# A change to a kernel

A Trainium2 kernel in Tile for eight cores. Each change is traced through the code before it is run; then its result is given, and at the end why.

## The inputs

From the reference program:

~~~python
kernel_name = 'mk_prb_d1_jaxref_r8_56cd9b'
~~~

The reference program's inputs, by name, type and shape, before any split over the cores:

~~~text
L0_attn_query: bfloat16 [16, 512, 128]
L0_attn_W_qkv: bfloat16 [384, 128]
L0_attn_b_qkv: bfloat16 [384]
L0_attn_W_out: bfloat16 [128, 128]
L0_attn_b_out: bfloat16 [128]
L0_attn_quantum_weights: bfloat16 [4, 8, 8]
L0_attn_photonic_phases: bfloat16 [16, 128]
L0_attn_entanglement_gates: bfloat16 [3, 8, 4]
L0_attn_superposition_logits: bfloat16 [4]
L0_ffn_Wg: bfloat16 [128, 8]
L0_ffn_W1: bfloat16 [8, 128, 512]
L0_ffn_b1: bfloat16 [8, 512]
L0_ffn_W2: bfloat16 [8, 512, 128]
L0_ffn_b2: bfloat16 [8, 128]
~~~

## The kernel

This version passes the check below.

~~~python
import math
import concourse.bass as bass
import concourse.tile as tile
from concourse import mybir
from concourse.libnrt import PhysicalAddress, get_dma_mask_from_physical, logical_to_physical_core_id
from concourse.masks import make_identity
F32 = mybir.dt.float32
BF16 = mybir.dt.bfloat16
U16 = mybir.dt.uint16
I32 = mybir.dt.int32
AF = mybir.ActivationFunctionType
OP = mybir.AluOpType
AX = mybir.AxisListType
PI = math.pi
def input_shard_spec():
    return {"L0_attn_query": (("core_a", "core_b", "hbm"), None, None)}
def kernel(tc: tile.TileContext, ins: dict, outs: list) -> None:
    nc = tc.nc
    v, s, g, t, sy = nc.vector, nc.scalar, nc.gpsimd, nc.tensor, nc.sync
    ins = {k: h[:] for k, h in ins.items()}
    x = ins["L0_attn_query"].flatten_outer_dims()
    out = outs[0][:].flatten_outer_dims()
    with (
        tc.tile_pool(name="con", bufs=1) as con,
        tc.tile_pool(name="wk", bufs=2) as wk,
        tc.tile_pool(name="hp", bufs=2, space=bass.MemoryType.PSUM) as hp,
        tc.tile_pool(name="fp", bufs=2, space=bass.MemoryType.PSUM) as fp,
        tc.tile_pool(name="ap", bufs=4, space=bass.MemoryType.PSUM) as ap,
    ):
        def C(shape, dt, name, tag=None):
            return con.tile(shape, dt, name=name, tag=tag or name)
        idf = C([128, 128], F32, "idf")
        make_identity(nc, idf[:])
        idb = C([128, 128], BF16, "idb")
        v.tensor_copy(idb[:], idf[:])
        xr = C([128, 8, 128], BF16, "xr")
        xv = x.rearrange("(r q) c -> r q c", q=8)
        for k in range(4):
            (sy if k % 2 == 0 else s).dma_start(out=xr[k * 32:k * 32 + 32], in_=xv[k * 32:k * 32 + 32])
        gt = C([128, 3, 8, 4], BF16, "gt")
        sy.dma_start(out=gt[:].rearrange("p a b c -> p (a b c)"),
                     in_=ins["L0_attn_entanglement_gates"].rearrange("a b c -> (a b c)").partition_broadcast(128))
        qwt = C([128, 4, 64], BF16, "qwt")
        sy.dma_start(out=qwt[:].rearrange("p a b -> p (a b)"),
                     in_=ins["L0_attn_quantum_weights"].rearrange("a b c -> (a b c)").partition_broadcast(128))
        ph = C([128, 1], BF16, "ph")
        pp = ins["L0_attn_photonic_phases"]
        sy.dma_start(out=ph[:], in_=bass.AP(pp.tensor, pp.offset, [[0, 8], [129, 16], [1, 1]]))
        wqkv = C([128, 3, 128], BF16, "wqkv")
        sy.dma_start(out=wqkv[:], in_=ins["L0_attn_W_qkv"].rearrange("(k p) c -> p k c", p=128))
        bq = C([1, 384], BF16, "bq")
        sy.dma_start(out=bq[:], in_=ins["L0_attn_b_qkv"].unsqueeze(0))
        wg16 = C([128, 8], BF16, "wg16")
        sy.dma_start(out=wg16[:], in_=ins["L0_ffn_Wg"])
        b1 = C([8, 512], BF16, "b1")
        sy.dma_start(out=b1[:], in_=ins["L0_ffn_b1"])
        b2 = C([64, 128], BF16, "b2")
        b2i = ins["L0_ffn_b2"]
        sy.dma_start(out=b2[:], in_=bass.AP(b2i.tensor, b2i.offset, [[128, 8], [0, 8], [1, 128]]))
        sl = C([128, 4], BF16, "sl")
        sy.dma_start(out=sl[:], in_=ins["L0_attn_superposition_logits"].partition_broadcast(128))
        wout = C([128, 128], BF16, "wout")
        sy.dma_start(out=wout[:], in_=ins["L0_attn_W_out"])
        bo = C([1, 128], BF16, "bo")
        sy.dma_start(out=bo[:], in_=ins["L0_attn_b_out"].unsqueeze(0))
        w1 = C([128, 8, 512], BF16, "w1")
        w1d = ins["L0_ffn_W1"].rearrange("e c h -> c e h")
        w2 = C([128, 8, 4, 128], BF16, "w2")
        w2d = ins["L0_ffn_W2"].rearrange("e (p b) c -> p e b c", b=4)
        for e in range(0, 8, 2):
            sy.dma_start(out=w1[:, e:e + 2, :], in_=w1d[:, e:e + 2, :])
            sy.dma_start(out=w2[:, e:e + 2], in_=w2d[:, e:e + 2])
        z0 = C([128, 1], F32, "z0")
        v.memset(z0[:], 0.0)
        z1 = C([128, 1], F32, "z1")
        s.activation(z1[:], z0[:], AF.Sqrt)
        eps = C([128, 1], F32, "eps")
        v.memset(eps[:], 1e-5)
        ones = C([1, 128], BF16, "ones")
        g.memset(ones[:], 1.0)
        mg = C([128, 4], F32, "mg")
        v.tensor_reduce(out=mg[:], in_=idf[:].rearrange("p (a g d) -> p g a d", a=2, g=4), axis=AX.XY, op=OP.add)
        mq = C([128, 8], F32, "mq")
        v.tensor_reduce(out=mq[:], in_=idf[:].rearrange("p (h q j) -> p q h j", h=2, q=8), axis=AX.XY, op=OP.add)
        md = C([128, 8], F32, "md")
        v.tensor_reduce(out=md[:], in_=idf[:].rearrange("p (q d) -> p q d", q=8), axis=AX.X, op=OP.add)
        def rsqrt(dst, a, n, its=2):
            yy = wk.tile([128, n], F32, name="yy", tag="yy%d" % n, bufs=1)
            v.tensor_scalar(dst.bitcast(I32), a.bitcast(I32), 1, None, OP.logical_shift_right)
            v.tensor_scalar(dst.bitcast(I32), dst.bitcast(I32), -1.0, 1597463007.0, OP.mult, OP.add)
            for _ in range(its):
                v.tensor_tensor(yy[:], dst, dst, OP.mult)
                v.scalar_tensor_tensor(yy[:], yy[:], -0.5, a, OP.mult, OP.mult)
                v.scalar_tensor_tensor(dst, yy[:], 1.5, dst, OP.add, OP.mult)
        st = C([128, 8, 6], F32, "st")
        mv = C([128, 8, 2], F32, "mv")
        for b in range(8):
            v.bn_stats(st[:, b, :], xr[:, b, :])
        for b in range(8):
            v.bn_aggr(mv[:, b, :], st[:, b, :])
        rstd = C([128, 8], F32, "rstd")
        ve = C([128, 8], F32, "ve")
        s.activation(ve[:], mv[:, :, 1], AF.Sqrt, bias=eps[:])
        v.reciprocal(rstd[:], ve[:])
        nmr = C([128, 8], F32, "nmr")
        v.scalar_tensor_tensor(nmr[:], mv[:, :, 0], -1.0, rstd[:], OP.mult, OP.mult)
        xn = C([128, 8, 128], F32, "xn")
        for b in range(8):
            if b % 2 == 0:
                v.tensor_scalar(xn[:, b, :], xr[:, b, :], mv[:, b, 0:1], rstd[:, b:b + 1], OP.subtract, OP.mult)
            else:
                lni = s.activation(xn[:, b, :], xr[:, b, :], AF.Identity, bias=nmr[:, b:b + 1], scale=rstd[:, b:b + 1])
        wqkT = C([128, 256], BF16, "wqkT")
        wvT = C([128, 128], F32, "wvT")
        wps = ap.tile([128, 3, 128], BF16, name="wps", tag="a")
        for k in range(3):
            t.transpose(wps[:, k, :], wqkv[:, k, :], idb[:])
        s.copy(wqkT[:], wps[:, 0:2, :].rearrange("p a b -> p (a b)"))
        s.copy(wvT[:], wps[:, 2, :])
        wg = C([128, 8], F32, "wg")
        v.tensor_copy(wg[:], wg16[:])
        b1p = hp.tile([128, 4, 8], BF16, name="b1p", tag="h")
        b1r = b1[:].rearrange("e (p b) -> e b p", b=4)
        for hb in range(4):
            t.transpose(b1p[:, hb, :], b1r[:, hb, :], idb[0:8, 0:8])
        b1t = C([128, 4, 8], F32, "b1t")
        v.tensor_copy(b1t[:], b1p[:])
        mk = C([64, 8], F32, "mk")
        v.tensor_reduce(out=mk[:], in_=idf[0:64, 0:64].rearrange("p (e q) -> p q e", e=8), axis=AX.X, op=OP.add)
        xT32 = C([128, 1024], F32, "xT32")
        xT16 = C([128, 1024], BF16, "xT16")
        xg32 = xT32[:].rearrange("c (p g) -> c g p", g=8)
        xg16 = xT16[:].rearrange("c (p g) -> c g p", g=8)
        for hh in range(2):
            xp = ap.tile([128, 4, 128], F32, name="xp", tag="a")
            for b in range(4):
                t.transpose(xp[:, b, :], xn[:, hh * 4 + b, :], idf[:])
            xci = s.copy(xT16[:, hh * 512:hh * 512 + 512], xp[:].rearrange("p a b -> p (a b)"))
            v.tensor_copy(xT32[:, hh * 512:hh * 512 + 512], xp[:].rearrange("p a b -> p (a b)"))
        ang = C([128, 91], F32, "ang")
        phf = C([128, 1], F32, "phf")
        v.tensor_copy(phf[:], ph[:])
        hp2 = C([128, 3, 7], F32, "hp2")
        v.tensor_scalar_mul(hp2[:], gt[:, :, 0:7, 1], 0.5)
        ht2 = C([128, 3, 7], F32, "ht2")
        v.tensor_scalar_mul(ht2[:], gt[:, :, 0:7, 0], 0.5)
        dl = C([128, 2, 6], F32, "dl")
        v.tensor_tensor(dl[:], hp2[:, 0:2, 1:7], hp2[:, 1:3, 0:6], OP.subtract)
        for c in range(2):
            ph_c = -c * PI / 2
            v.tensor_scalar(ang[:, c * 7:c * 7 + 7], hp2[:, 0, :], -1.0, ph_c, OP.mult, OP.add)
            a7 = ang[:, 14:18].rearrange("p (k c) -> p k c", c=2)
            v.tensor_scalar(a7[:, :, c], hp2[:, 1:3, 6], -1.0, ph_c, OP.mult, OP.add)
            v.memset(ang[:, 18 + c:19 + c], ph_c)
            ad = ang[:, 20:44].rearrange("p (k c h) -> p k c h", k=2, c=2)
            v.tensor_scalar_add(ad[:, :, c, :], dl[:], ph_c)
            al = ang[:, 44:86].rearrange("p (c k i) -> p c k i", c=2, k=3)
            v.tensor_scalar_add(al[:, c], ht2[:], -(1 - 2 * c) * PI / 4)
        v.tensor_scalar(ang[:, 0:20], ang[:, 0:20], phf[:], None, OP.add)
        v.tensor_scalar_mul(ang[:, 86:87], phf[:], 2.0)
        v.tensor_scalar_add(ang[:, 87:91], qwt[:, :, 0], -PI / 2)
        rr = C([128, 91], F32, "rr")
        v.tensor_scalar_add(ang[:], ang[:], PI / 2)
        MG = 12582912.0
        v.tensor_scalar(rr[:], ang[:], 1.0 / (2 * PI), MG, OP.mult, OP.add)
        v.tensor_scalar_add(rr[:], rr[:], -MG)
        v.scalar_tensor_tensor(ang[:], rr[:], -2 * PI, ang[:], OP.mult, OP.add)
        PIF = 3.1415925
        v.tensor_scalar(ang[:], ang[:], PIF, -PIF, OP.min, OP.max)
        T = C([128, 91], F32, "T")
        with tc.issue_after(xci.ins):
            sin = s.activation(T[:], ang[:], AF.Sin)
        lam = C([128, 2, 3, 7], F32, "lam")
        v.tensor_scalar(lam[:].rearrange("p a b c -> p (a b c)"), T[:, 44:86], math.sqrt(2.0), -1.0, OP.mult, OP.add)
        le0 = C([128, 2, 7], F32, "le0")
        v.tensor_tensor(le0[:], lam[:, :, 0, :], T[:, 0:14].rearrange("p (c i) -> p c i", c=2), OP.mult)
        Td = T[:, 20:44].rearrange("p (k c h) -> p k c h", k=2, c=2)
        nsd = C([128, 2, 6], F32, "nsd")
        v.tensor_scalar_mul(nsd[:], Td[:, :, 1, :], -1.0)
        kap = C([128, 4], F32, "kap")
        v.tensor_tensor(kap[:], T[:, 87:91], T[:, 87:91], OP.mult)
        v.tensor_scalar(kap[:], kap[:], -0.0225, 0.0625, OP.mult, OP.add)
        lc = C([128, 4, 6], F32, "lc")
        for j, (c, co) in enumerate(((0, Td[:, 0, 0]), (1, Td[:, 0, 1]), (0, nsd[:, 0]), (1, Td[:, 0, 0]))):
            v.tensor_tensor(lc[:, j], co, lam[:, c, 1, 0:6], OP.mult)
        l7 = C([128, 2], F32, "l7")
        v.tensor_tensor(l7[:], lam[:, :, 1, 6], T[:, 14:16], OP.mult)
        dg = C([128, 46, 128], BF16, "dg", "qbd")
        def diag(h):
            cols = [Td[:, 0, 0, h:h + 1], Td[:, 0, 1, h:h + 1], nsd[:, 0, h:h + 1]] + [lc[:, j, h:h + 1] for j in range(4)]
            for j, col in enumerate(cols):
                g.tensor_scalar(dg[:, j * 6 + h, :], idb[:], col, 1.0, OP.mult, OP.mult)
        for h in range(5):
            diag(h)
        P2 = C([128, 2, 64], BF16, "P2")
        for c in range(2):
            v.tensor_tensor(P2[:, c], idb[:, 0:64], idb[:, 64:128], OP.add)
        cf = C([128, 27, 2], F32, "cf")
        v.tensor_copy(cf[:, 0:6, :].rearrange("p h c -> p c h"), Td[:, 1])
        v.tensor_copy(cf[:, 6:12, 0], nsd[:, 1])
        v.tensor_copy(cf[:, 6:12, 1], Td[:, 1, 0])
        v.tensor_copy(cf[:, 12:14, :], T[:, 16:20].rearrange("p (k c) -> p k c", c=2))
        for m in (0, 6):
            v.tensor_tensor(cf[:, 14 + m:20 + m, :].rearrange("p h c -> p c h"), cf[:, m:m + 6, :].rearrange("p h c -> p c h"),
                            lam[:, :, 2, 0:6], OP.mult)
        v.tensor_tensor(cf[:, 26, :], cf[:, 12, :], lam[:, :, 2, 6], OP.mult)
        rt = C([128, 27, 128], BF16, "rt", "D9")
        rt4 = rt[:].rearrange("p m (c x) -> p m c x", c=2)
        def regroup(eng, m0, m1):
            eng.tensor_tensor(rt4[:, m0:m1], P2[:].unsqueeze(1).to_broadcast([128, m1 - m0, 2, 64]),
                              cf[:, m0:m1, :].unsqueeze(3).to_broadcast([128, m1 - m0, 2, 64]), OP.mult)
        swp = C([128, 128], BF16, "swp")
        v.tensor_copy(swp[:, 0:64], idb[:, 64:128])
        v.tensor_scalar_mul(swp[:, 64:128], idb[:, 0:64], -1.0)
        qk16 = C([128, 16, 8, 16], BF16, "qk16", "Q4")
        sq = C([128, 8, 256], F32, "sq", "S16")
        ss = C([128, 8, 16], F32, "ss")
        nr = C([128, 8, 16], F32, "nr")
        pjs = []
        for pr in range(4):
            pj = ap.tile([128, 2, 256], F32, name="pj", tag="a")
            pjs.append(pj)
            t.matmul(pj[:], ones[:], bq[:, 0:256].unsqueeze(1).to_broadcast([1, 2, 256]), start=True, stop=False)
            for bb in range(2):
                ssm = t.matmul(pj[:, bb, :], xg16[:, pr * 2 + bb], wqkT[:], start=False, stop=(bb == 1))
            s.activation(sq[:, pr * 2:pr * 2 + 2, :], pj[:], AF.Square)
            ssr = v.tensor_reduce(out=ss[:, pr * 2:pr * 2 + 2, :],
                            in_=sq[:, pr * 2:pr * 2 + 2, :].rearrange("p b (h d) -> p b h d", d=16), axis=AX.X, op=OP.add)
        tmp = C([128, 8, 1024], BF16, "tmp")
        gate, last, pe_gate = [sin], [sin], [ssm]
        def experts():
            def second(n, e, hT):
                fo = fp.tile([128, 512], F32, name="fo", tag="f")
                for hb in range(4):
                    t.matmul(fo[:], w2[:, e, hb, :], hT[:, hb, :], start=(hb == 0), stop=(hb == 3))
                v.tensor_tensor(tmp[:, e, n * 512:n * 512 + 512], fo[:], cwB[:, e, n * 512:n * 512 + 512], OP.mult)
            prev = None
            for n in range(2):
                for e in range(8):
                    w1r = w1[:, e, :].rearrange("c (p b) -> c b p", b=4)
                    hT = wk.tile([128, 4, 512], BF16, name="hT", bufs=3)
                    with tc.issue_after(gate[0].ins), tc.issue_after(pe_gate[0].ins):
                        for hb in range(4):
                            hps = hp.tile([128, 512], F32, name="hps", tag="h")
                            t.matmul(hps[:], w1r[:, hb, :], xT16[:, n * 512:n * 512 + 512], start=True, stop=True)
                            last[0] = s.activation(hT[:, hb, :], hps[:], AF.Gelu, bias=b1t[:, hb, e:e + 1])
                    if prev:
                        second(*prev)
                    prev = (n, e, hT)
                    yield
            second(*prev)
        ffn = experts()
        def pump(n=1):
            for _ in range(n):
                next(ffn, None)
        pump()
        gps = fp.tile([128, 8, 8], F32, name="gps", tag="f")
        for q in range(8):
            t.matmul(gps[:, q, :], xT32[:, q * 128:q * 128 + 128], wg[:], start=True, stop=True)
        vn = C([128, 8, 128], F32, "vn")
        sqv = C([128, 8, 128], F32, "sqv")
        ssv = C([128, 8, 8], F32, "ssv")
        nrv = C([128, 8, 8], F32, "nrv")
        def project_v(hh):
            pv = fp.tile([128, 4, 128], F32, name="pv", tag="f")
            t.matmul(pv[:], ones[:], bq[:, 256:384].unsqueeze(1).to_broadcast([1, 4, 128]), start=True, stop=False)
            for b in range(4):
                t.matmul(pv[:, b, :], xg32[:, hh * 4 + b], wvT[:], start=False, stop=(b == 3))
            s.copy(vn[:, hh * 4:hh * 4 + 4, :], pv[:])
            s.activation(sqv[:, hh * 4:hh * 4 + 4, :], pv[:], AF.Square)
        project_v(0)
        ssf = ss[:].rearrange("p a b -> p (a b)")
        v.tensor_scalar_max(ssf, ssf, 1e-24)
        rsqrt(nr[:].rearrange("p a b -> p (a b)"), ssf, 128)
        for pr in range(4):
            qkm = v.tensor_tensor(qk16[:, :, pr * 2:pr * 2 + 2, :].rearrange("p h b d -> p b h d"),
                            pjs[pr][:].rearrange("p b (h d) -> p b h d", d=16),
                            nr[:, pr * 2:pr * 2 + 2, :].unsqueeze(3).to_broadcast([128, 2, 16, 16]), OP.mult)
        X = C([128, 8, 2, 128], BF16, "X", "xn")
        X2 = C([128, 7, 256], BF16, "X2")
        for hh in range(2):
            xp2 = ap.tile([128, 4, 2, 128], BF16, name="xp2", tag="a")
            for h4 in range(4):
                h = hh * 4 + h4
                for w in range(2):
                    xpi = t.transpose(xp2[:, h4, w, :], qk16[:, w * 8 + h].rearrange("p g d -> p (g d)"), idb[:])
            xi = v.tensor_copy(X[:, hh * 4:hh * 4 + 4], xp2[:])
            n = 4 - hh
            x2i = s.activation(X2[:, hh * 4:hh * 4 + n, :], xp2[:, 0:n].rearrange("p a b c -> p a (b c)"), AF.Square)
        gate[0], pe_gate[0] = x2i, xpi
        with tc.issue_after(xi.ins):
            gs = C([128, 8, 8], F32, "gs")
            v.tensor_copy(gs[:], gps[:])
            m1 = C([128, 8], F32, "m1")
            m2 = C([128, 8], F32, "m2")
            v.tensor_reduce(out=m1[:], in_=gs[:], axis=AX.X, op=OP.max)
            eq = C([128, 8, 8], F32, "eq")
            v.tensor_tensor(eq[:], gs[:], m1[:].unsqueeze(2).to_broadcast([128, 8, 8]), OP.is_equal)
            v.scalar_tensor_tensor(gs[:], eq[:], -1e30, gs[:], OP.mult, OP.add)
            v.tensor_reduce(out=m2[:], in_=gs[:], axis=AX.X, op=OP.max)
            eq2 = C([128, 8, 8], F32, "eq2")
            v.tensor_tensor(eq2[:], gs[:], m2[:].unsqueeze(2).to_broadcast([128, 8, 8]), OP.is_equal)
            v.tensor_tensor(m1[:], m1[:], m2[:], OP.subtract)
            s.activation(m1[:], m1[:], AF.Tanh, scale=0.5)
            v.tensor_scalar(m1[:], m1[:], 0.5, 0.5, OP.mult, OP.add)
            v.tensor_scalar(m2[:], m1[:], -1.0, 1.0, OP.mult, OP.add)
            cw = C([128, 8, 8], F32, "cw")
            cwq = cw[:].rearrange("p e q -> p q e")
            v.tensor_tensor(eq[:], eq[:], m1[:].unsqueeze(2).to_broadcast([128, 8, 8]), OP.mult)
            v.tensor_tensor(eq2[:], eq2[:], m2[:].unsqueeze(2).to_broadcast([128, 8, 8]), OP.mult)
            cwi = v.tensor_tensor(cwq, eq[:], eq2[:], OP.add)
            cwp = fp.tile([64, 128], F32, name="cwp", tag="f")
            t.transpose(cwp[:], cw[:].rearrange("p e q -> p (e q)"), idf[:])
            cwT = C([64, 128], BF16, "cwT")
            s.copy(cwT[:], cwp[:])
            cwd = tc.dram_tile([64, 128], BF16, name="cwd")
            sy.dma_start(out=cwd[:, :], in_=cwT[:])
            cwB = C([128, 8, 1024], BF16, "cwB", "S16")
            for e in range(0, 8, 2):
                sy.dma_start(out=cwB[:, e:e + 2].rearrange("p e m -> p (e m)"),
                             in_=cwd[e * 8:e * 8 + 16, :].rearrange("a b -> (a b)").partition_broadcast(128))
        with tc.issue_after(xpi.ins), tc.issue_after(x2i.ins):
            project_v(1)
        pump(2)
        Y3 = C([128, 3, 2, 8, 128], BF16, "Y3")
        Xf = X[:].rearrange("p h w q -> p h (w q)")
        groups = ((0, 4), (4, 7))
        def group_tiles(name, n):
            return [wk.tile([128, n, h1 - h0, 256], BF16, name="%s%d" % (name, gi), bufs=1) for gi, (h0, h1) in enumerate(groups)]
        F = group_tiles("F", 2)
        Y = wk.tile([128, 2, 7, 256], BF16, name="Y")
        for gi, (h0, h1) in enumerate(groups):
            for c in range(2):
                for i in range(h0, h1):
                    fi = (v, g)[c].tensor_scalar(F[gi][:, c, i - h0, :], X2[:, i, :], le0[:, c, i:i + 1],
                                            T[:, c * 7 + i:c * 7 + i + 1], OP.mult, OP.add)
            for c in range(2):
                y0i = v.tensor_tensor(Y[:, c, h0:h1], F[gi][:, c], Xf[:, h0 + 1:h1 + 1, :], OP.mult)
        with tc.issue_after(y0i.ins):
            for hh in range(2):
                v.tensor_reduce(out=ssv[:, hh * 4:hh * 4 + 4, :],
                                in_=sqv[:, hh * 4:hh * 4 + 4, :].rearrange("p b (h d) -> p b h d", d=16), axis=AX.X, op=OP.add)
            ssvf = ssv[:].rearrange("p a b -> p (a b)")
            v.tensor_scalar_max(ssvf, ssvf, 1e-24)
            rsqrt(nrv[:].rearrange("p a b -> p (a b)"), ssvf, 64)
        sg = C([128, 8, 16], F32, "sg")
        vs = C([128, 8, 8, 16], BF16, "vs")
        with tc.issue_after(fi.ins):
            diag(5)
            for c in range(2):
                g.tensor_scalar(dg[:, 42 + c, :], idb[:], T[:, 14 + c:15 + c], 1.0, OP.mult, OP.mult)
                g.tensor_scalar(dg[:, 44 + c, :], idb[:], l7[:, c:c + 1], 1.0, OP.mult, OP.mult)
            regroup(g, 0, 27)
        for k in range(2):
            S2 = group_tiles("S2", 2)
            F = group_tiles("F", 2)
            ct = group_tiles("ct", 1)
            for gi, h0, h1 in ((0, 0, 2), (0, 2, 4), (1, 4, 7)):
                o = gi * 4
                s.activation(S2[gi][:, :, h0 - o:h1 - o, :].rearrange("p c h n -> p c (h n)"),
                             Y[:, :, h0:h1, :].rearrange("p c h n -> p c (h n)"), AF.Square)
                cth = ct[gi][:, 0, h0 - o:h1 - o]
                v.tensor_tensor(cth, S2[gi][:, 0, h0 - o:h1 - o], S2[gi][:, 1, h0 - o:h1 - o], OP.add)
                n = min(h1, 6) - h0
                for c in range(2):
                    v.tensor_tensor(F[gi][:, c, h0 - o:h0 - o + n], cth[:, 0:n], Y[:, c, h0 + 1:h0 + n + 1, :], OP.mult)
                if h1 == 7:
                    v.tensor_tensor(F[gi][:, 0, 2, :], cth[:, 2], Xf[:, 7, :], OP.mult)
            if k == 1:
                for hh in range(2):
                    b4 = slice(hh * 4, hh * 4 + 4)
                    with tc.issue_after(fi.ins):
                        g.tensor_tensor(vn[:, b4].rearrange("p b (h d) -> p b h d", d=16),
                                        vn[:, b4].rearrange("p b (h d) -> p b h d", d=16),
                                        nrv[:, b4].unsqueeze(3).to_broadcast([128, 4, 8, 16]), OP.mult)
                    v.tensor_reduce(out=sg[:, b4], in_=vn[:, b4].rearrange("p b (h d) -> p b d h", d=16), axis=AX.X, op=OP.add)
                    v.tensor_scalar(sg[:, b4], sg[:, b4], 0.0, 2.0, OP.is_ge, OP.mult)
                    v.tensor_scalar_add(sg[:, b4], sg[:, b4], -1.0)
                    g.tensor_tensor(vs[:, :, b4].rearrange("p h g d -> p g h d"),
                                    vn[:, b4].rearrange("p g (h d) -> p g h d", d=16),
                                    sg[:, b4].unsqueeze(2).to_broadcast([128, 4, 8, 16]), OP.mult)
            Yn = wk.tile([128, 2, 7, 256], BF16, name="Y") if k == 0 else None
            pump()
            if k == 0:
                for h in range(7):
                    z = ap.tile([128, 2, 256], F32, name="z", tag="a")
                    for c in range(2):
                        if h == 6:
                            mm = [(42 + c, Xf[:, 7, :]), (44 + c, F[1][:, 0, 2, :])]
                        else:
                            Fh = F[h // 4][:, :, h % 4, :]
                            mm = [(c * 6 + h, Y[:, 0, h + 1, :]), ((12, 0)[c] + h, Y[:, 1, h + 1, :]),
                                  (18 + c * 6 + h, Fh[:, 0]), (30 + c * 6 + h, Fh[:, 1])]
                        for j, (m, rhs) in enumerate(mm):
                            t.matmul(z[:, c, :], dg[:, m, :], rhs, start=(j == 0), stop=(j == len(mm) - 1))
                    (v.tensor_copy, s.copy)[h % 2](Yn[:, :, h, :], z[:])
                qbd = C([128, 2, 4, 8, 128], BF16, "qbd")
            else:
                def transpose_v():
                    VL = C([128, 8, 2, 8, 8], BF16, "VL")
                    vp = ap.tile([128, 8, 128], BF16, name="vp", tag="a")
                    for h in range(8):
                        t.transpose(vp[:, h, :], vs[:, h].rearrange("p g d -> p (g d)"), idb[:])
                    vpr = vp[:].rearrange("p j (q x hf) -> p hf x q j", q=8, hf=2)
                    for hf in range(2):
                        s.copy(VL[:, :, hf], vpr[:, hf])
                    VT = C([128, 8, 128], BF16, "VT", "Q4")
                    vp2 = ap.tile([128, 8, 128], BF16, name="vp2", tag="a")
                    for k in range(8):
                        t.transpose(vp2[:, k, :], VL[:, k].rearrange("p a b c -> p (a b c)"), idb[:])
                    v.tensor_copy(VT[:], vp2[:])
                    Vb = C([128, 64, 8, 16], BF16, "Vb")
                    for q in range(8):
                        g.tensor_scalar(Vb[:, :, q, :], VT[:].rearrange("p a (b d) -> p (a b) d", d=16), mq[:, q:q + 1], 1.0,
                                        OP.mult, OP.mult)
                    return Vb
                for h0 in (0, 2, 4, 6):
                    gi, o = h0 // 4, h0 % 4
                    zs = [ap.tile([128, 2, 2, 128], F32, name="z", tag="a") for gh in range(2)]
                    for i in range(2):
                        h = h0 + i
                        if h == 7:
                            mm = [(13, Xf[:, 7, :])]
                        elif h == 6:
                            mm = [(12, Xf[:, 7, :]), (26, F[gi][:, 0, 2, :])]
                        else:
                            mm = [(c * 6 + h, Y[:, c, h + 1, :]) for c in range(2)]
                            mm += [(14 + c * 6 + h, F[gi][:, c, o + i, :]) for c in range(2)]
                        for j, (m, rhs) in enumerate(mm):
                            for gh in range(2):
                                lo = slice(gh * 64, gh * 64 + 64)
                                t.matmul(zs[gh][:, i].rearrange("p w q -> p (w q)"), rt[lo, m, :], rhs[lo],
                                         start=(j == 0), stop=(j == len(mm) - 1))
                    for gh in range(2):
                        (s.copy, v.tensor_copy)[gh](Y3[:, 0:2, gh, h0:h0 + 2, :].rearrange("p w h q -> p h w q"), zs[gh][:])
                    if h0 == 4:
                        Vb = transpose_v()
                    if o == 2:
                        hs = slice(h0 - 2, h0 + 2)
                        for gh in range(2):
                            kp = ap.tile([128, 512], F32, name="kp", tag="a")
                            t.matmul(kp[:], swp[:], Y3[:, 1, gh, hs, :], start=True, stop=True)
                            s.copy(Y3[:, 2, gh, hs, :], kp[:].rearrange("p (h q) -> p h q", h=4))
                        for g4 in (3, 0, 1, 2):
                            if g4 == 3 and h0 == 2:
                                g.tensor_scalar(qbd[:, :, g4, hs], Y3[:, 0, :, hs, :], mg[:, g4:g4 + 1], 1.0, OP.mult, OP.mult)
                            else:
                                v.tensor_scalar(qbd[:, :, g4, hs], Y3[:, 0, :, hs, :], mg[:, g4:g4 + 1], None, OP.mult)
            Y = Yn
            if k == 1:
                pump(2)
        wor = C([128, 8, 128], BF16, "wor")
        wor8 = C([128, 8, 8, 16], BF16, "wor8")
        v.tensor_copy(wor8[:], wout[:].rearrange("o (i d) -> o i d", d=16).unsqueeze(2).to_broadcast([128, 8, 8, 16]))
        for hh in range(2):
            wops = ap.tile([128, 4, 128], F32, name="wops", tag="a")
            for i4 in range(4):
                i = hh * 4 + i4
                t.matmul(wops[:, i4, :], wor8[:, i].rearrange("o q d -> o (q d)"), idb[:], start=True, stop=True)
            v.tensor_scalar(wor[:, hh * 4:hh * 4 + 4], wops[:], T[:, 86:87], None, OP.mult)
        slm = C([128, 1], F32, "slm")
        v.tensor_reduce(out=slm[:], in_=sl[:], axis=AX.X, op=OP.max)
        sup = C([128, 4], F32, "sup")
        v.tensor_scalar(sup[:], sl[:], slm[:], None, OP.subtract)
        e6 = C([128, 4], F32, "e6")
        sm = C([128, 1], F32, "sm")
        e12 = C([128, 1], F32, "e12")
        v.memset(e12[:], 1e-12)
        def soft(sb, after):
            sqs = sqss[sb]
            A = wk.tile([128, 32, 8], F32, name="A", bufs=2)
            sqv = sqs[:].rearrange("p g a b c -> p (g a) b c")
            v.tensor_tensor(A[:], sqv[:, :, 0, :], sqv[:, :, 1, :], OP.add)
            mx = wk.tile([128, 32], F32, name="mx", bufs=2)
            v.tensor_reduce(out=mx[:], in_=A[:], axis=AX.X, op=OP.max)
            v.tensor_tensor(A[:], A[:], mx[:].unsqueeze(2).to_broadcast([128, 32, 8]), OP.subtract)
            E_ = wk.tile([128, 4, 32, 8], F32, name="E_", tag="Y")
            Z = wk.tile([128, 128], F32, name="Z", bufs=2)
            with tc.issue_after(after.ins):
                for c in range(4):
                    ei = s.activation(E_[:, c], A[:], AF.Exp, scale=kap[:, c:c + 1])
            Ev = E_[:].rearrange("p c n j -> p (c n) j")
            v.tensor_reduce(out=Z[:], in_=Ev, axis=AX.X, op=OP.add)
            v.reciprocal(Z[:], Z[:])
            evi = v.tensor_tensor(Ev, Ev, Z[:].unsqueeze(2).to_broadcast([128, 128, 8]), OP.mult)
            if sb == 0:
                with tc.issue_after(ei.ins):
                    ei = s.activation(sup[:], sup[:], AF.Exp)
                    with tc.issue_after(evi.ins):
                        v.tensor_reduce(out=sm[:], in_=sup[:], axis=AX.X, op=OP.add)
                        v.reciprocal(sm[:], sm[:])
                        v.tensor_scalar(sup[:], sup[:], sm[:], None, OP.mult)
                        v.tensor_scalar_mul(e6[:], sup[:], 1e-6)
            return Ev, ei
        def root(Ev, after):
            w16 = wk.tile([128, 4, 2, 128], BF16, name="w16", bufs=2)
            with tc.issue_after(after.ins):
                r = s.activation(w16[:].rearrange("p a b c -> p (a b c)"), Ev.rearrange("p a b -> p (a b)"), AF.Sqrt, bias=e12[:])
            w16s.append(w16)
            return r
        sqss, w16s = [], []
        for sb in range(2):
            sqs = C([128, 2, 16, 2, 8], F32, "sqs%d" % sb, ("X2", "sqv")[sb])
            sqss.append(sqs)
            sps = [ap.tile([128, 16, 16], F32, name="sp%d" % gh, tag="a") for gh in range(2)]
            for col in range(16):
                if col == 0:
                    pump()
                hf, q = col // 8, col % 8
                for gh in range(2):
                    for tt in range(4):
                        p = q * 16 + sb * 8 + tt * 2 + hf
                        sl_ = t.matmul(sps[gh][tt * 32:tt * 32 + 32, col, :], qbd[:, gh, :, :, p].rearrange("p a b -> p (a b)"),
                                       Y3[:, 1:3, gh, :, p], start=True, stop=True)
            for gh in range(2):
                sqa = s.activation(sqs[:, gh].rearrange("p a b c -> p (a b c)"), sps[gh][:].rearrange("p a b -> p (a b)"), AF.Square)
        Ev0, ei = soft(0, sqa)
        Ev1, ei = soft(1, ei)
        r0 = root(Ev0, ei)
        gate[0] = root(Ev1, r0)
        wob = C([128, 8, 8, 128], BF16, "wob", "qbd")
        for q in range(8):
            g.tensor_scalar(wob[:, :, q, :], wor[:], md[:, q:q + 1], 1.0, OP.mult, OP.mult)
        b2x = C([64, 8, 128], BF16, "b2x")
        for q in range(8):
            g.tensor_scalar(b2x[:, q], b2[:], mk[:, q:q + 1], 1.0, OP.mult, OP.mult)
        am = C([128, 4, 2, 512], BF16, "am", "D9")
        for sb in range(2):
            w16 = w16s[sb]
            wT = C([128, 4, 2, 128], BF16, "wT%d" % sb, ("xn", "vn")[sb])
            wp = ap.tile([128, 4, 2, 128], BF16, name="wp", tag="a")
            for c in range(4):
                for gh in range(2):
                    t.transpose(wp[:, c, gh, :], w16[:, c, gh, :], idb[:])
                v.tensor_scalar(wT[:, c], wp[:, c], sup[:, c:c + 1], None, OP.mult)
            Wb = wk.tile([128, 4, 4, 2, 64], BF16, name="Wb", tag=("F0", "S20")[sb], bufs=1)
            for th in range(2):
                wvs = [ap.tile([128, 4, 2, 8, 8], F32, name="wv%d" % hf, tag="a") for hf in range(2)]
                for t2 in range(2):
                    for gg in range(8):
                        for hf in range(2):
                            lo = hf * 64
                            tt = th * 2 + t2
                            o = tt * 32 + (gg % 4) * 8
                            t.matmul(wvs[hf][:, :, t2, gg, :],
                                     Vb[lo:lo + 64, (sb * 4 + tt) * 8 + gg].rearrange("p a b -> p (a b)"),
                                     wT[lo:lo + 64, :, gg // 4, o:o + 8], start=True, stop=True)
                for hf in range(2):
                    s.copy(Wb[:, :, th * 2:th * 2 + 2, hf, :], wvs[hf][:].rearrange("p c t g i -> p c t (g i)"))
            Wi = Wb[:].rearrange("p c t f u -> p c (t f u)").bitcast(U16)
            amb = am[:, :, sb]
            ami = amb.bitcast(U16)
            v.tensor_scalar(ami, Wi, 0x7FFF, None, OP.bitwise_and)
            v.tensor_scalar(Wi, Wi, 0x8000, None, OP.bitwise_and)
            for c in range(4):
                v.tensor_scalar(amb[:, c], amb[:, c], e6[:, c:c + 1], sup[:, c:c + 1], OP.max, OP.min)
            v.tensor_tensor(ami, ami, Wi, OP.bitwise_or)
            v.tensor_tensor(amb[:, 0:2], amb[:, 0:2], amb[:, 2:4], OP.add)
            v.tensor_tensor(amb[:, 0], amb[:, 0], amb[:, 1], OP.add)
        outr = out.rearrange("(k r q) c -> r k q c", k=8, q=8)
        yo = [C([128, 512], BF16, "yo%d" % n) for n in range(2)]
        ev = [C([128, 8, 512], BF16, "ev%d" % n, ("Vb", "Y3")[n]) for n in range(2)]
        with tc.collective(replica_groups=[list(range(8))], shared_outs=[e_[:] for e_ in ev], sems=2) as cc:
            ms = am[:, 0].rearrange("p s (r i) -> p (s r) i", i=8)
            def begin(n):
                yp = ap.tile([128, 4, 128], F32, name="yp", tag="a")
                t.matmul(yp[:], ones[:], bo[:].unsqueeze(1).to_broadcast([1, 4, 128]), start=True, stop=False)
                t.matmul(yp[:], cwT[:], b2x[:, n * 4:n * 4 + 4], start=False, stop=False)
                t.matmul(yp[:], idb[:], xr[:, n * 4:n * 4 + 4, :], start=False, stop=False)
                return yp
            def add(yp, n, e, stop=False):
                for q4 in range(4):
                    m = (n * 4 + q4) * 128
                    t.matmul(yp[:, q4, :], tmp[:, e, m:m + 128], idb[:], start=False, stop=(stop and q4 == 3))
            def attend(yp, n, stop=False):
                for i in range(8):
                    t.matmul(yp[:], ms[:, :, i], wob[:, i, n * 4:n * 4 + 4, :], start=False, stop=(stop and i == 7))
            yp = begin(0)
            for e in range(8):
                add(yp, 0, e)
            attend(yp, 0, True)
            v.tensor_copy(yo[0][:], yp[:].rearrange("p q c -> p (q c)"))
            yp = begin(1)
            for _ in ffn:
                pass
            for e in range(7):
                add(yp, 1, e)
            attend(yp, 1)
            add(yp, 1, 7, True)
            v.tensor_copy(yo[1][:], yp[:].rearrange("p q c -> p (q c)"))
            for arm in tc.SwitchCoreId([mybir.EngineType.Pool, mybir.EngineType.SP]):
                rank = arm.logical % 8
                root = PhysicalAddress.from_phys(logical_to_physical_core_id(arm.logical - rank, arm.node_id_4) % 128,
                                                 node_id=arm.node_id_4)
                for n in range(2):
                    cc.remote_dma(ev[n][:, rank, :], yo[n][:], remote_sem=cc.sems[n], pid=root.pnc, routing_id=root.rid,
                                  dma_engine_mask=get_dma_mask_from_physical(arm.pa.phys, root.phys))
                if rank == 0:
                    for n in range(2):
                        peers = [PhysicalAddress.from_phys(logical_to_physical_core_id(arm.logical + r, arm.node_id_4) % 128,
                                                           node_id=arm.node_id_4) for r in range(8)]
                        inc = sum(get_dma_mask_from_physical(p.phys, root.phys).bit_count() for p in peers)
                        cc.wait_inc(cc.sems[n], inc, acquire=[ev[n][:]])
                        sy.dma_start(out=outr[:, :, n * 4:n * 4 + 4, :], in_=ev[n][:].rearrange("r k (q c) -> r k q c", q=4))
~~~

## The check

Each version is built for the chip and then run in the instruction-level simulator with its race detector on. The run must end, and the outputs must be finite and agree with the reference within bounds. A version can fail by a data race, a semaphore race, a deadlock, NaN or inf, wrong values, a read of memory that it has not written, or a refusal by the build. The simulator fills memory that was never written with NaN and refuses most reads of bytes that still belong to an earlier tile. Tile gives a tile its slot at its first write; tiles of one tag take their slots in the order in which the code first writes them, while other ready work may be reordered; a deadlock over slots is found when the kernel is built. The race detector takes semaphore waits and drains, with what follows from them, as order. Queue order serves between TensorE's matmuls and transposes, except in the row-tile case below; on another engine it does not order a compute instruction's write after an earlier compute instruction's read, whatever the distance. It also counts as data races, when nothing orders them, two engines on one PSUM bank and 32-partition quadrant, reads included; two matmuls from different row tiles of one tiling mode into one bank and quadrant; and two Pool instructions in which different Q7 cores both read or both write the same 16 partitions, the cores being counted from each operand's start partition. A wait on an engine's compute instruction covers its earlier compute instructions. Most reads of SBUF or PSUM bytes last written under another tensor's name are refused, padding included.

## Change 1, to the kernel above

~~~diff
--- before.py
+++ after.py
@@ -82,8 +82,8 @@
         v.tensor_reduce(out=mg[:], in_=idf[:].rearrange("p (a g d) -> p g a d", a=2, g=4), axis=AX.XY, op=OP.add)
         mq = C([128, 8], F32, "mq")
         v.tensor_reduce(out=mq[:], in_=idf[:].rearrange("p (h q j) -> p q h j", h=2, q=8), axis=AX.XY, op=OP.add)
-        md = C([128, 8], F32, "md")
-        v.tensor_reduce(out=md[:], in_=idf[:].rearrange("p (q d) -> p q d", q=8), axis=AX.X, op=OP.add)
+        md = C([128, 2], F32, "md")
+        v.tensor_reduce(out=md[:], in_=idf[:].rearrange("p (a b d) -> p b a d", a=4, b=2), axis=AX.XY, op=OP.add)
         def rsqrt(dst, a, n, its=2):
             yy = wk.tile([128, n], F32, name="yy", tag="yy%d" % n, bufs=1)
             v.tensor_scalar(dst.bitcast(I32), a.bitcast(I32), 1, None, OP.logical_shift_right)
@@ -464,8 +464,8 @@
         v.tensor_scalar(sup[:], sl[:], slm[:], None, OP.subtract)
         e6 = C([128, 4], F32, "e6")
         sm = C([128, 1], F32, "sm")
-        e12 = C([128, 1], F32, "e12")
-        v.memset(e12[:], 1e-12)
+        sup2 = C([128, 4], F32, "sup2")
+        e12 = C([128, 4], F32, "e12")
         def soft(sb, after):
             sqs = sqss[sb]
             A = wk.tile([128, 32, 8], F32, name="A", bufs=2)
@@ -486,19 +486,22 @@
             if sb == 0:
                 with tc.issue_after(ei.ins):
                     ei = s.activation(sup[:], sup[:], AF.Exp)
-                    with tc.issue_after(evi.ins):
-                        v.tensor_reduce(out=sm[:], in_=sup[:], axis=AX.X, op=OP.add)
-                        v.reciprocal(sm[:], sm[:])
-                        v.tensor_scalar(sup[:], sup[:], sm[:], None, OP.mult)
-                        v.tensor_scalar_mul(e6[:], sup[:], 1e-6)
+                    v.tensor_reduce(out=sm[:], in_=sup[:], axis=AX.X, op=OP.add)
+                    v.reciprocal(sm[:], sm[:])
+                    v.tensor_scalar(sup[:], sup[:], sm[:], None, OP.mult)
+                    v.tensor_scalar_mul(e6[:], sup[:], 1e-6)
+                    v.tensor_tensor(sup2[:], sup[:], sup[:], OP.mult)
+                    v.tensor_scalar_mul(e12[:], sup2[:], 1e-12)
             return Ev, ei
         def root(Ev, after):
             w16 = wk.tile([128, 4, 2, 128], BF16, name="w16", bufs=2)
             with tc.issue_after(after.ins):
-                r = s.activation(w16[:].rearrange("p a b c -> p (a b c)"), Ev.rearrange("p a b -> p (a b)"), AF.Sqrt, bias=e12[:])
+                for c in range(4):
+                    r = s.activation(w16[:, c].rearrange("p b c -> p (b c)"), Ev[:, c * 32:c * 32 + 32].rearrange("p a b -> p (a b)"),
+                                     AF.Sqrt, bias=e12[:, c:c + 1], scale=sup2[:, c:c + 1])
             w16s.append(w16)
             return r
-        sqss, w16s = [], []
+        sqss, sqas, w16s = [], [], []
         for sb in range(2):
             sqs = C([128, 2, 16, 2, 8], F32, "sqs%d" % sb, ("X2", "sqv")[sb])
             sqss.append(sqs)
@@ -514,12 +517,13 @@
                                        Y3[:, 1:3, gh, :, p], start=True, stop=True)
             for gh in range(2):
                 sqa = s.activation(sqs[:, gh].rearrange("p a b c -> p (a b c)"), sps[gh][:].rearrange("p a b -> p (a b)"), AF.Square)
-        Ev0, ei = soft(0, sqa)
+            sqas.append(sqa)
+        Ev0, ei = soft(0, sqas[0])
         Ev1, ei = soft(1, ei)
         r0 = root(Ev0, ei)
         gate[0] = root(Ev1, r0)
-        wob = C([128, 8, 8, 128], BF16, "wob", "qbd")
-        for q in range(8):
+        wob = C([128, 8, 2, 128], BF16, "wob", "qbd")
+        for q in range(2):
             g.tensor_scalar(wob[:, :, q, :], wor[:], md[:, q:q + 1], 1.0, OP.mult, OP.mult)
         b2x = C([64, 8, 128], BF16, "b2x")
         for q in range(8):
@@ -532,7 +536,8 @@
             for c in range(4):
                 for gh in range(2):
                     t.transpose(wp[:, c, gh, :], w16[:, c, gh, :], idb[:])
-                v.tensor_scalar(wT[:, c], wp[:, c], sup[:, c:c + 1], None, OP.mult)
+            v.tensor_copy(wT[:, :, 0], wp[:, :, 0])
+            s.copy(wT[:, :, 1], wp[:, :, 1])
             Wb = wk.tile([128, 4, 4, 2, 64], BF16, name="Wb", tag=("F0", "S20")[sb], bufs=1)
             for th in range(2):
                 wvs = [ap.tile([128, 4, 2, 8, 8], F32, name="wv%d" % hf, tag="a") for hf in range(2)]
@@ -562,32 +567,44 @@
         ev = [C([128, 8, 512], BF16, "ev%d" % n, ("Vb", "Y3")[n]) for n in range(2)]
         with tc.collective(replica_groups=[list(range(8))], shared_outs=[e_[:] for e_ in ev], sems=2) as cc:
             ms = am[:, 0].rearrange("p s (r i) -> p (s r) i", i=8)
-            def begin(n):
-                yp = ap.tile([128, 4, 128], F32, name="yp", tag="a")
-                t.matmul(yp[:], ones[:], bo[:].unsqueeze(1).to_broadcast([1, 4, 128]), start=True, stop=False)
-                t.matmul(yp[:], cwT[:], b2x[:, n * 4:n * 4 + 4], start=False, stop=False)
-                t.matmul(yp[:], idb[:], xr[:, n * 4:n * 4 + 4, :], start=False, stop=False)
+            def begin(P):
+                yp = ap.tile([128, 2, 128], F32, name="yp", tag="a")
+                t.matmul(yp[:], ones[:], bo[:].unsqueeze(1).to_broadcast([1, 2, 128]), start=True, stop=False)
+                t.matmul(yp[:], cwT[:], b2x[:, P * 2:P * 2 + 2], start=False, stop=False)
+                t.matmul(yp[:], idb[:], xr[:, P * 2:P * 2 + 2, :], start=False, stop=False)
                 return yp
-            def add(yp, n, e, stop=False):
-                for q4 in range(4):
-                    m = (n * 4 + q4) * 128
-                    t.matmul(yp[:, q4, :], tmp[:, e, m:m + 128], idb[:], start=False, stop=(stop and q4 == 3))
-            def attend(yp, n, stop=False):
+            def add(P, e, stop=False):
+                for q2 in range(2):
+                    m = (P * 2 + q2) * 128
+                    t.matmul(yps[P][:, q2, :], tmp[:, e, m:m + 128], idb[:], start=False, stop=(stop and q2 == 1))
+            def attend(Ps, stop=False):
                 for i in range(8):
-                    t.matmul(yp[:], ms[:, :, i], wob[:, i, n * 4:n * 4 + 4, :], start=False, stop=(stop and i == 7))
-            yp = begin(0)
+                    for P in Ps:
+                        lo = slice(P * 32, P * 32 + 32)
+                        t.matmul(yps[P][:], ms[lo, :, i], wob[lo, i], start=False, stop=(stop and i == 7))
+            def send_ready(P):
+                (v.tensor_copy, s.copy)[P % 2](yo[P // 2][:, P % 2 * 256:P % 2 * 256 + 256], yps[P][:].rearrange("p q c -> p (q c)"))
+            yps = [begin(0), begin(1)]
             for e in range(8):
-                add(yp, 0, e)
-            attend(yp, 0, True)
-            v.tensor_copy(yo[0][:], yp[:].rearrange("p q c -> p (q c)"))
-            yp = begin(1)
+                add(0, e)
+                add(1, e)
+                if e % 2 == 0:
+                    pump()
+            yps += [begin(2), begin(3)]
+            for e in range(4):
+                add(2, e)
+                add(3, e)
+            attend((0, 1), True)
+            for P in range(2):
+                send_ready(P)
+            attend((2, 3))
             for _ in ffn:
                 pass
-            for e in range(7):
-                add(yp, 1, e)
-            attend(yp, 1)
-            add(yp, 1, 7, True)
-            v.tensor_copy(yo[1][:], yp[:].rearrange("p q c -> p (q c)"))
+            for e in range(4, 8):
+                for P in (2, 3):
+                    add(P, e, e == 7)
+            for P in (2, 3):
+                send_ready(P)
             for arm in tc.SwitchCoreId([mybir.EngineType.Pool, mybir.EngineType.SP]):
                 rank = arm.logical % 8
                 root = PhysicalAddress.from_phys(logical_to_physical_core_id(arm.logical - rank, arm.node_id_4) % 128,
~~~

### Trace

1. The hunks in order.
 - `md`: [128,8] becomes [128,2], reduced over `a` and `d`.
 - `e12`: a memset [128,1] becomes a computed [128,4]; `sup2` [128,4] is new in `con`.
 - `soft`: the `evi` block is removed, and `sup2` and `e12` are written on VectorE.
 - `root`: one Sqrt becomes four, with pointer `scale` and `bias`.
 - `sqas`: `soft(0)` is now gated on the last Square of sb=0.
 - `wob`: [128,8,8,128] becomes [128,8,2,128], tag "qbd".
 - `wT`: four scaled evacuations become one VectorE and one ScalarE copy out of `wp`.
 - Tail: two `yp` tiles become four `yps` tiles of tag "a"; `attend` contracts 32 partitions per P; pumps are added; `send_ready` splits `yo` between two engines.

2. `md`: "p (a b d) -> p b a d" with a=4, b=2 gives d=16. Column b is 1 where floor(p/16) mod 2 equals b. Each identity row holds a single one, so the sum is 1 or 0. The [128,2,4,16] view reduced over XY yields [128,2], as `mg` does with its four-way view. The only reader is `wob`, with q in 0..1. Shapes agree.

3. Is the 32-partition contraction the same sum? Before, `wob[p,i,q]` was `wor[p,i]` where p lies in [16q,16q+16), else 0. Output q therefore needed only those 16 partitions. Now P holds q=2P and 2P+1, and `lo` is [32P,32P+32). For P=0, b=0 takes 0..15 and b=1 takes 16..31. For P=3, b=0 takes 96..111 (q=6) and b=1 takes 112..127 (q=7). The dropped partitions multiplied zeros. `ms[lo,:,i]` is [32,128] with step 8, `wob[lo,i]` is [32,2,128], and the output is [128,2,128]. Values close.

4. Scaling: before, wT = sup·sqrt(E+1e-12). Now it is sqrt(sup²·E + sup²·1e-12), which is the same for sup > 0. `sup` comes from `sl`, broadcast over all partitions, so scaling before or after the transpose makes no difference. `Ev[:, c*32:c*32+32]` is 32·8=256 elements, and `w16[:, c]` is 2·128=256. Scale and bias are F32 [128,1] slices, the form already used by `lni`.

5. Are `sup2` and `e12` written before `root` reads them? `soft(0)` traces `v.tensor_tensor(sup2[:], sup[:], sup[:], OP.mult)` and `v.tensor_scalar_mul(e12[:], sup2[:], 1e-12)`. Both calls to `root` come later, so Tile records the dependency. The in-place normalization of `sup` precedes both. Dropping `issue_after(evi.ins)` removes only a scheduling edge; the data edge from the Exp on `sup` remains.

6. Does the gate on `sqas[0]` form a cycle? Soft 0's Exps follow the Squares of sb=0, the Exp on `sup` follows them, soft 1's Exps follow that, then the roots. The second Squares need scores from PE, which need `qbd`, `Y3` and two "a" slots; none depends on the Exps. `E_` keeps the first-write order Y, Yn, E_0, E_1 on tag "Y". No cycle.

7. `wp` is 4·2·128·2 = 2048 bytes, exactly one bank. Can `v.tensor_copy(wT[:, :, 0], wp[:, :, 0])` and `s.copy(wT[:, :, 1], wp[:, :, 1])` collide in it? The Trainium skill's PSUM page says that two engines reading one bank and quadrant do collide. Tile, however, serializes any same-bank pair of two engines within a tensor, and both reads go through the one tile `wp`. Both halves of `wT` are written before the matmuls that read `wT[lo:lo + 64, :, gg // 4, ...]`. Closed by Tile's bank tracking.

8. `wob`: 8·2·128·2 = 4096 bytes in a tag sized by `qbd` (16384), so nothing grows. Both q are written over all 128 partitions before `attend` reads. The Pool operands start at partition 0, so each core keeps its own 16 partitions.

9. Pump count. Earlier calls: 1, then 2, then one for k=0, one for k=1, `pump(2)`, and one per sb: 9 in all. The ninth next runs trip index 8 (n=1,e=0) and then `second(0,7)`. So all of `tmp` for n=0 is written before `add(0,e)` and `add(1,e)`, whose columns are 0..511. New pumps at e=0,2,4,6 reach 13. The thirteenth runs index 12 (n=1,e=4) and `second(1,3)`. `add(2,e)` and `add(3,e)` for e in 0..3 read columns 512..1023 of experts 0..3, whose last writer is that `second(1,3)`. The remaining e=4..7 follow `for _ in ffn`. The count closes with no slack: one pump fewer would have left expert 3 unwritten.

10. Slots: "a" has 4 bufs and four `yps` are live together, each 1 KiB padded to a bank. Do the pumped experts need a fifth? They take `hps` from `hp` and `fo` from `fp`, two banks each, and 4+2+2=8. `wp` and `wvs` are first written earlier and released by evacuations that do not depend on `yps`. No later "a" tile exists. No slot deadlock.

11. Accumulation: each `yps[P]` opens with its own `start=True` over all 256 columns and 128 output partitions, and no other group shares its bank. P=0,1 end with `stop` at i=7; P=2,3 end at e=7, q2=1. Interleaving between banks leaves the bits alone.

12. Row tiles: `attend` alternates rows 0 and 32, then 64 and 96. Do two row tiles of one mode meet in a bank? Each P has its own tile, so the concurrent pairs write different banks. The remaining pair is within `yps[1]`: `ones` with K=1 at row 0 and `attend` at row 32, possibly both in 32-row mode. Between them stand the K=128 `idb` matmul in `begin` and the K=128 `add` matmuls into the same bank. These span every row group and are of another mode, so queue order holds on both sides. The skill's TensorE page says that matmuls start and end in program order. After `attend((2, 3))` the next writes are again K=128. Closed by `t.matmul(yp[:], idb[:], xr[...])`, though the detector's treatment of this chain is not printed.

13. Is start partition 96 legal for the stationary and moving operands? The TensorE page lists row positions 0/32/64/96 and measures four row tiles at K=32. Both operands start at the same partition.

14. `send_ready`: P=0 goes by VectorE to columns 0..255 of `yo[0]`, P=1 by ScalarE to 256..511; P=2,3 do the same in `yo[1]`. The `yps` banks differ. `remote_dma` reads all of `yo[n]`, so Tile waits on both writers. Column P%2·256 + q2·128 equals q4·128 with n·4+q4 = 2P+q2, matching `outr`. Semaphores and increments are untouched.

15. Weighing: values, pump count, slots and bank sharing all close. The riskiest access is `attend` at rows 32, 64 and 96 into banks opened by a K=1 matmul at row 0; the K=128 matmuls between them close it, leaving some doubt about the detector's rule. The forecast is a pass.

Verdict before the run: it passes the check (chance of passing: 75 in 100).

### Result

The version failed with a data race.

~~~text
concourse.bass_interp.WorkerRaceCondition: Worker process crashed during simulation: 1 (exit code 1), 2 (exit code 1), 3 (exit code 1), 4 (exit code 1), 5 (exit code 1), 6 (exit code 1), 7 (exit code 1), 8 (exit code 1)
Worker 1 raised bass_rust.PsumBankConflict: PSUM bank conflict (core 0): PE WRITE(yp_1569) and the earlier PE WRITE(yp_1569) both use PSUM bank 4, partitions 0-31, and nothing orders them: the earlier instruction is PE instruction #1443 and engine PE is only synchronized with PE instructions through #1431. PSUM collision: two Tensor Engine matmuls from different row tiles (stationary operands at SBUF partitions 0 and 64, tiling mode 32x128) write the same PSUM bank quadrant (partitions 0-127 and 0-127) without ordering. The PE array runs different row tiles of one tiling mode concurrently; on  [cut]
Prior Instruction I-1570 :  PE Matmult out=[dt.float32@yp_1569_set:[[256, 128], [1, 256]]] in=[dt.bfloat16@bo_141_set:[[128, 1], [0, 2], [1, 128]], dt.bfloat16@ones_159_set:[[128, 1], [1, 128]]] start_tensor_calc=True stop_tensor_calc=False tile_size=(32, 128) tile_position=(0, 0) ldweights=False  update:S[PE_88]+=5 layer=timed_kernel
Current Instruction I-1611 :  PE Matmult out=[dt.float32@yp_1569_set:[[256, 128], [1, 256]]] in=[dt.bfloat16@wob_1245_set+131072:[[2048, 32], [1, 256]], dt.bfloat16@am_1257_set+262144:[[4096, 32], [8, 128]]] start_tensor_calc=False stop_tensor_calc=False tile_size=(32, 128) tile_position=(64, 0) ldweights=False  layer=timed_kernel
Prior Instruction Traceback:
File "kernel.py", line 593, in kernel
yps += [begin(2), begin(3)]
File "kernel.py", line 572, in begin
t.matmul(yp[:], ones[:], bo[:].unsqueeze(1).to_broadcast([1, 2, 128]), start=True, stop=False)
~~~

## Trying a fix

The message names two TensorE writes to one `yp` tile. The earlier, PE #1443, is the `ones` by `bo` matmul of `begin`, called from `yps += [begin(2), begin(3)]`: mode 32x128, row 0. The current one reads `wob` at 131072/2048 = partition 64, so it is `attend` for P=2. PE is synchronized only through #1431. The text is cut after the concurrency remark. Step 12 dismissed this kind of pair: K=128 matmuls stand between, but the detector does not take queue order across row tiles of one tiling mode in one bank and quadrant. The change's `lo` slice set it off; before, `attend` used all rows. P=3 pairs rows 0 and 96, P=1 rows 0 and 32, the latter likely covered by later waits. The opening matmul can leave 32-row mode: `idb` against `bo` on all 128 partitions gives the same bias and mends every P at once.

~~~diff
--- before.py
+++ after.py
@@ -62,6 +62,6 @@
         wout = C([128, 128], BF16, "wout")
         sy.dma_start(out=wout[:], in_=ins["L0_attn_W_out"])
-        bo = C([1, 128], BF16, "bo")
-        sy.dma_start(out=bo[:], in_=ins["L0_attn_b_out"].unsqueeze(0))
+        bo = C([128, 128], BF16, "bo")
+        sy.dma_start(out=bo[:], in_=ins["L0_attn_b_out"].partition_broadcast(128))
         w1 = C([128, 8, 512], BF16, "w1")
         w1d = ins["L0_ffn_W1"].rearrange("e c h -> c e h")
@@ -570,5 +570,5 @@
             def begin(P):
                 yp = ap.tile([128, 2, 128], F32, name="yp", tag="a")
-                t.matmul(yp[:], ones[:], bo[:].unsqueeze(1).to_broadcast([1, 2, 128]), start=True, stop=False)
+                t.matmul(yp[:], idb[:], bo[:].unsqueeze(1).to_broadcast([128, 2, 128]), start=True, stop=False)
                 t.matmul(yp[:], cwT[:], b2x[:, P * 2:P * 2 + 2], start=False, stop=False)
                 t.matmul(yp[:], idb[:], xr[:, P * 2:P * 2 + 2, :], start=False, stop=False)
~~~

Each `yp` tile then holds 32-row matmuls from one row tile only, at 32P. The bias, residual and expert matmuls use K=128, and the `cwT` matmul is the only one in 64-row mode. `idb` copies `bo` exactly into every output row, still with `start=True`. `bo` keeps 256 bytes per partition, so the space total stays. The remaining risk is a later fault in the unreached tail, such as the split `yo` copies or the accuracy of the rescaled roots. Chance of passing: 86 in 100.

The patched version passed the check.

The run bears out the cause: with the opener as `idb` against `bo` on all 128 partitions, the check passes, and the patched version was not run on a chip. The patch cures the fault, since no 32-row write at row 0 is left in a `yp` tile that `attend` writes at rows 32, 64 or 96, and its lines ask for no wait. It gives up the one-partition `bo` load. Within their own tiles the `pj` and `pv` openers meet only K=128 matmuls, and they need no change.

## Why change 1 failed

The deciding rule is in the check's text and the message: queue order does not serve between two matmuls from different row tiles of one tiling mode into one bank and quadrant, so a wait or a drain, or what follows from one, must order them. In the kernel before change 1 `attend` used all 128 rows, so the opener was the only 32-row write to a `yp` tile.

The PSUM page measures real collisions between such tiles. Whether the matmuls between keep these two apart on a chip is not run.

The trace in hindsight. Step 12 went wrong. It found the right kind of pair, then closed it with "queue order holds on both sides". That assumed order passes through an intermediate matmul of another mode. The printed check excepts different row tiles of one tiling mode in one bank and quadrant from queue order and takes only waits and drains, with what follows from them, as order; the `idb` matmul is neither.

It also called `yps[1]` "the remaining pair", although `yps[2]` and `yps[3]` open at row 0 and are attended at rows 64 and 96. The reported tile is the one from `begin(2)`.

Step 15 named the riskiest access correctly but rested on that closure. The pump count in step 9 stands, and the patched version passes with it unchanged.

To carry over. When a full-height matmul is cut into 32-row or 64-row contractions, compare its row tile with that of every other write of the same tiling mode to that PSUM bank and quadrant; in 32-row mode this includes a K=1 bias opener. A full-height matmul between two row tiles is not counted as order by this check; only waits and drains, with what follows from them, are.
